# A change to a kernel

A Trainium2 kernel in raw Bass. Each change is traced through the code before it is run; then its result is given, and at the end why.

## The inputs

The reference program's inputs, by name, type and shape:

~~~text
L0_attn_x: float32 [1, 2048, 128]
L0_attn_Wq: float32 [128, 1024]
L0_attn_bq: float32 [1024]
L0_attn_Wk: float32 [128, 1024]
L0_attn_bk: float32 [1024]
L0_attn_Wv: float32 [128, 1024]
L0_attn_bv: float32 [1024]
L0_attn_Wo: float32 [1024, 128]
L0_attn_bo: float32 [128]
L0_ffn_gate_w: float32 [128, 8]
L0_ffn_w1: float32 [8, 128, 512]
L0_ffn_b1: float32 [8, 512]
L0_ffn_w2: float32 [8, 512, 128]
L0_ffn_b2: float32 [8, 128]
~~~

## The kernel

This version passes the check below. Parts that the changes do not touch are left out, as marked.

~~~python
import math
from contextlib import ExitStack
import numpy as np
import concourse.bass as bass
from concourse import mybir
ALU = mybir.AluOpType
ACT = mybir.ActivationFunctionType
F32 = mybir.dt.float32
F32R = mybir.dt.float32r
U32 = mybir.dt.uint32
P = 128
T, D = 2048, 128
H, DH = 16, 64
HD = H * DH
E, F = 8, 512
EPS = 1e-5
DEN_MIN = 1e-6
NC = T // P
SC = 4
NS = NC // SC
ST = SC * P
NP = H // 2
VW = DH + 1
CS = 2 * VW
GH = 4
NG = H // GH
FB = F // P
EJ = 2
QK_JOBS = 2 * NP
KN_JOBS = 2 * SC
BIG_JOBS = QK_JOBS + KN_JOBS
V_JOBS = 2 * SC
GROUPS = SC * NG
FRONT = []
# ... lines 35 to 41 left out
KT_DONE = NP
OT_AT, WO_AT, YT_AT, GATE_AT = ("qk", 2), ("qk", 4), ("qk", 11), ("qk", 14)
NORM_AFTER, YLOW_AFTER = 2, 5
def j_of(k):
    return sum(kind != "v" for kind, _ in FRONT[:k + 1])
STEPS = EJ * NS
def moe_block(nc, x, Wq, bq, Wk, bk, Wv, bv, Wo, bo, gate_w, w1, b1, w2, b2,
              c_rot, c_mask, c_ident, c_iota, out):
    with ExitStack() as ctx:
        def sb(name, shape, dt=F32):
            return ctx.enter_context(nc.sbuf_tensor(name, shape, dt))
        def sem(name):
            return ctx.enter_context(nc.semaphore(name))
        ps = ctx.enter_context(nc.psum_tensor("ps", [P, 8, 512], F32))
# ... lines 56 to 63 left out
        bcols = sb("bcols", [P, 2 * NP + E * FB])
# ... lines 65 to 69 left out
        ident = sb("ident", [P, P])
# ... lines 71 to 73 left out
        st6 = sb("st6", [P, NC, 6])
        rstd = sb("rstd", [P, NC + SC])
        veps = sb("veps", [P, NC])
        xh = sb("xh", [P, SC, D])
        xT_hi = sb("xT_hi", [P, ST], F32R)
        xT_lo = sb("xT_lo", [P, ST], F32R)
        qT = sb("qT", [P, NP, ST])
        kT = sb("kT", [P, NP, ST])
        kn = sb("kn", [P, SC, HD])
        w_in = [kn[:, k, :] for k in range(3)]
        vb = sb("vb", [P, 2, HD // 2])
        vcs = sb("vcs", [P, SC, H, 2, VW])
        cs4 = sb("cs4", [P, 2, SC])
        am = sb("am", [P, 2, 2, 2 * P])
        state = sb("state", [P, NP, CS])
        tc = sb("tc", [P, 2, 2, GH // 2, VW])
        tcs = sb("tcs", [P, 2, H, VW])
        rden = sb("rden", [P, 2, H])
# ... lines 92 to 102 left out
        yTall = sb("yTall", [P, 2, T], F32R)
# ... lines 104 to 108 left out
        holder = sb("holder", [P, 1])
        gap = sb("gap", [P, SC])
        th = sb("th", [P, SC])
        wts = sb("wts", [P, 2, SC])
        hot = sb("hot", [P, SC, E])
        comb = sb("comb", [P, SC, E])
        comb_all = sb("comb_all", [P, NC, E])
        combT = sb("combT", [E, SC, P])
        w1_in = sb("w1_in", [P, EJ, F])
        w1_hi = w_hi[0][:].rearrange("p (j f) -> p j f", j=EJ)
        w1_lo = w_lo[0][:].rearrange("p (j f) -> p j f", j=EJ)
        b1_now = sb("b1_now", [P, EJ * FB])
        w2_sb = sb("w2_sb", [P, EJ, FB, D])
        hT = qT[:].rearrange("p (a b) t -> p a b t", a=2)
        acc = x_sb
        x_in = [sem(f"x_in{k}") for k in range(NS)]
        c_in = sem("c_in")
        wl_in = [sem(f"wl_in{k}") for k in range(3)]
        brow_in = sem("brow_in")
        memsets = sem("memsets")
        bT_ps = sem("bT_ps")
        bT_ok = sem("bT_ok")
# ... lines 131 to 153 left out
        v_rot = sem("v_rot")
# ... lines 155 to 158 left out
        o_ps = sem("o_ps")
        tc_ok = sem("tc_ok")
        tcs_ok = sem("tcs_ok")
        st_ok = sem("st_ok")
# ... lines 163 to 174 left out
        yT_all = sem("yT_all")
# ... lines 176 to 178 left out
        comb_ok = sem("comb_ok")
        cT_ps = sem("cT_ps")
        cT_ok = sem("cT_ok")
        b2_ps = sem("b2_ps")
        acc0_ok = sem("acc0_ok")
        w1_load = [sem(f"w1_load{j}") for j in range(EJ)]
        w2_load = [sem(f"w2_load{j}") for j in range(EJ)]
        w1hi_ok = sem("w1hi_ok")
        w1lo_ok = sem("w1lo_ok")
        b1_ok = sem("b1_ok")
        h_ps = sem("h_ps")
        h_ok = sem("h_ok")
        y_ps = sem("y_ps")
        y_ok = sem("y_ok")
        stored = sem("stored")
        block = ctx.enter_context(nc.Block())
        f32 = lambda ap: ap.bitcast(F32)
        @block.sync
        def _(sp):
            xv = x.rearrange("a (c p) d -> p (a c) d", p=P)
            sp.dma_start(x_sb[:, 0:SC, :], xv[:, 0:SC, :]).then_inc(x_in[0], 16)
            sp.dma_start(w_in[1], Wk).then_inc(wl_in[1], 16)
            sp.dma_start(w_in[0], Wq).then_inc(wl_in[0], 16)
            sp.dma_start(w_in[2], Wv).then_inc(wl_in[2], 16)
            for k in range(1, NS):
                sp.dma_start(x_sb[:, k * SC:(k + 1) * SC, :], xv[:, k * SC:(k + 1) * SC, :]).then_inc(x_in[k], 16)
            sp.dma_start(wo_sb[:], Wo.rearrange("(b p) n -> p b n", p=P)).then_inc(c_in, 16)
            for j in range(EJ):
                sp.dma_start(w1_in[:, j, :], w1[j]).then_inc(w1_load[j], 16)
                sp.dma_start(w2_sb[:, j, :, :], w2[j].rearrange("(b p) d -> p b d", p=P)).then_inc(w2_load[j], 16)
            with sp.Fori(1, E // EJ) as i:
                for j in range(EJ):
                    sp.wait_ge(w1hi_ok, i * EJ + (j + 1 - EJ))
                    sp.wait_ge(w1lo_ok, i * EJ + (j + 1 - EJ))
                    sp.dma_start(w1_in[:, j, :], w1[bass.ds(i * EJ + j, 1), :, :].rearrange("e d f -> d (e f)")
                                 ).then_inc(w1_load[j], 16)
                    sp.wait_ge(y_ps, i * STEPS + (j + 1 - EJ) * NS)
                    sp.dma_start(w2_sb[:, j, :, :], w2[bass.ds(i * EJ + j, 1), :, :].rearrange("e (b p) d -> p (e b) d", p=P)
                                 ).then_inc(w2_load[j], 16)
            ov = out.rearrange("a (c p) d -> p (a c) d", p=P)
            for k in range(NS):
                sp.wait_ge(y_ok, E * NS - NS + k + 1)
                sp.dma_start(ov[:, k * SC:(k + 1) * SC, :], acc[:, k * SC:(k + 1) * SC, :]).then_inc(stored, 16)
            sp.wait_ge(stored, 16 * NS)
        @block.gpsimd
        def _(pool):
            pool.memset(neg_half[:], -0.5).then_inc(memsets, 1)
            pool.memset(state[:], 0.0).then_inc(memsets, 1)
            pool.memset(x_sb[:, NC:, :], 0.0).then_inc(memsets, 1)
            pool.memset(mv[:, NC:, :], 0.0).then_inc(memsets, 1)
            pool.memset(rstd[:, NC:], 0.0).then_inc(memsets, 1)
            pool.wait_ge(memsets, 5)
            for k in range(NS):
                pool.wait_ge(var1, k + 1)
                pool.tensor_tensor(rstd[:, k * SC:(k + 1) * SC], veps[:, k * SC:(k + 1) * SC],
                                   neg_half[:, 0:SC], ALU.pow).then_inc(rstd1_ok, 1)
            def normalise(i, c):
                pool.wait_ge(rden_ok, i * SC + c + 1)
                if c >= 2:
                    pool.wait_ge(oT_ps, i * 2 * SC + 2 * (c - 1))
                pool.tensor_tensor(on[:, c % 2, :, :], tcs[:, c % 2, :, 0:DH],
                                   rden[:, c % 2, :, None].broadcast_to([P, H, DH]), ALU.mult
                                   ).then_inc(on_ok, 1)
            def tail(i):
                pool.wait_ge(var2, i + 1)
                pool.tensor_tensor(rstd2[:], veps2[:], neg_half[:, 0:SC], ALU.pow).then_inc(rstd2_ok, 1)
                pool.wait_ge(yThi_ok, i + 1)
                pool.tensor_copy(yTall[:, 0, bass.ds(i * ST, ST)], f32(yT_hi[:])).then_inc(yT_all, 1)
                pool.wait_ge(yTlo_ok, i + 1)
                pool.tensor_copy(yTall[:, 1, bass.ds(i * ST, ST)], f32(yT_lo[:])).then_inc(yT_all, 1)
            for c in range(SC):
                normalise(0, c)
            with pool.Fori(1, NS) as i:
                tail(i - 1)
                for c in range(SC):
                    if c < 2:
                        pool.wait_ge(oT_ps, (i - 1) * 2 * SC + 2 * (c + SC - 1))
                    normalise(i, c)
            tail(NS - 1)
        @block.scalar
        def _(act):
            act.dma_start(brows[0:NP, :], bq.rearrange("(r p) -> r p", p=P)).then_inc(brow_in, 16)
            act.dma_start(brows[NP:2 * NP, :], bk.rearrange("(r p) -> r p", p=P)).then_inc(brow_in, 16)
            act.dma_start(brows[2 * NP:, :], b1.rearrange("e (b p) -> (e b) p", p=P)).then_inc(brow_in, 16)
            act.dma_start(ident[:], c_ident).then_inc(brow_in, 16)
            act.dma_start(rot[:], c_rot.rearrange("p (a c) -> p a c", a=2)).then_inc(c_in, 16)
            act.dma_start(mask[:], c_mask).then_inc(c_in, 16)
            act.dma_start(bv_all[:], bv.rearrange("(a n) -> a n", a=1).broadcast_to([P, HD])).then_inc(c_in, 16)
            act.dma_start(bo_all[:], bo.rearrange("(a n) -> a n", a=1).broadcast_to([P, D])).then_inc(c_in, 16)
            act.dma_start(gate_sb[:], gate_w).then_inc(c_in, 16)
            act.dma_start(b2_sb[:], b2).then_inc(c_in, 16)
            act.dma_start(iota[:], c_iota).then_inc(c_in, 16)
            act.wait_ge(memsets, 1)
            act.activation(warm[:], neg_half[:, 0:1], ACT.Gelu)
            for k in (1, 0, 2):
                act.wait_ge(wl_in[k], 16)
                act.activation(w_hi[k][:], w_in[k], ACT.Copy).then_inc(whi_ok, 1)
                if k == 1:
                    act.wait_ge(bT_ps, 1)
                    act.activation(bcols[:], ps[:, 7, 0:2 * NP + E * FB], ACT.Copy).then_inc(bT_ok, 1)
                    act.wait_ge(xT_ps, 1)
                    act.activation(xT_hi[:], ps[:, 6, :], ACT.Copy).then_inc(xThi_ok, 1)
            act.wait_ge(c_in, 16 * 8)
            act.activation(gate_hi[:], gate_sb[:], ACT.Copy).then_inc(whi_ok, 1)
            act.wait_ge(bT_ok, 1)
            def turn_out(i, c):
                for half in range(2):
                    act.wait_ge(oT_ps, i * 2 * SC + 2 * c + half + 1)
                    act.activation(oT[:, c % 2, half * 4:half * 4 + 4, :],
                                   ps[:, 6 + half, :].rearrange("p (a b) -> p a b", b=P), ACT.Copy
                                   ).then_inc(oT_ok, 1)
            def front(i, tail):
                for k, (kind, j) in enumerate(FRONT):
                    if kind == "qk":
                        dst = (kT if j < NP else qT)[:, j % NP, :]
                        col = (NP if j < NP else 0) + j % NP
                        act.wait_ge(big_ps, i * BIG_JOBS + j_of(k))
                        act.activation(dst, ps[:, (j_of(k) - 1) % 4, :], ACT.Relu, bias=bcols[:, col:col + 1]
                                       ).then_inc(big_ok, 1)
                    if kind == "kn":
                        act.wait_ge(big_ps, i * BIG_JOBS + j_of(k))
                        act.activation(kn[:, j // 2, (j % 2) * 512:(j % 2) * 512 + 512], ps[:, (j_of(k) - 1) % 4, :],
                                       ACT.Copy).then_inc(big_ok, 1)
                    if tail and (kind, j) == OT_AT:
                        turn_out(i - 1, SC - 1)
                    if tail and (kind, j) == YT_AT:
                        act.wait_ge(yT_ps, i)
                        act.activation(yT_hi[:], ps[:, 6, :], ACT.Copy).then_inc(yThi_ok, 1)
            def x_turned(i):
                act.wait_ge(xT_ps, i + 1)
                act.activation(xT_hi[:], ps[:, 6, :], ACT.Copy).then_inc(xThi_ok, 1)
            def comb_turned(i):
                act.wait_ge(cT_ps, i + 1)
                act.activation(combT[:], ps[0:E, 7, :].rearrange("p (a b) -> p a b", b=P), ACT.Copy).then_inc(cT_ok, 1)
            def attention(i, tail):
                for n in range(GROUPS):
                    c, g = n // NG, n % NG
                    act.wait_ge(o_ps, i * GROUPS + n + 1)
                    if n >= 2:
                        act.wait_ge(tcs_ok, i * GROUPS + n - 1)
                    act.activation(tc[:, n % 2, :, :, :],
                                   ps[:, 2 + 2 * (n % 2):4 + 2 * (n % 2), 0:2 * CS]
                                   .rearrange("p a (b s v) -> p a b s v", b=2, s=2)[:, :, :, 0, :],
                                   ACT.Copy, scale=cs4[:, 0, c:c + 1]).then_inc(tc_ok, 1)
                    if tail and n == 1:
                        act.wait_ge(gap_ok, i)
                        act.activation(th[:], gap[:], ACT.Tanh, scale=0.5).then_inc(th_ok, 1)
                    if tail and n == 3:
                        comb_turned(i - 1)
                    if g == 2 and c >= 1:
                        turn_out(i, c - 1)
                    if n == GROUPS - 2:
                        x_turned(i + 1)
            front(0, False)
            attention(0, False)
            with act.Fori(1, NS) as i:
                front(i, True)
                attention(i, True)
            turn_out(NS - 1, SC - 1)
            act.wait_ge(yT_ps, NS)
            act.activation(yT_hi[:], ps[:, 6, :], ACT.Copy).then_inc(yThi_ok, 1)
            act.wait_ge(gap_ok, NS)
            act.activation(th[:], gap[:], ACT.Tanh, scale=0.5).then_inc(th_ok, 1)
            comb_turned(NS - 1)
            with act.Fori(0, E // EJ) as i:
                act.activation(b1_now[:], bcols[:, bass.ds(i * EJ * FB + 2 * NP, EJ * FB)], ACT.Copy).then_inc(b1_ok, 1)
                act.wait_ge(b1_ok, i + 1)
                for j in range(EJ):
                    act.wait_ge(w1_load[j], i * 16 + 16)
                    act.activation(w1_hi[:, j, :], w1_in[:, j, :], ACT.Copy).then_inc(w1hi_ok, 1)
                for n in range(STEPS):
                    j = n // NS
                    if n >= 2:
                        act.wait_ge(y_ps, i * STEPS + n - 1)
                    for b in range(FB):
                        act.wait_ge(h_ps, (i * STEPS + n) * FB + b + 1)
                        bank = (n * FB + b) % 4
                        act.activation(hT[:, n % 2, b, :], ps[:, bank, :], ACT.Gelu,
                                       bias=b1_now[:, j * FB + b:j * FB + b + 1]).then_inc(h_ok, 1)
                act.wait_ge(h_ok, i * STEPS * FB + STEPS * FB)
        @block.vector
        def _(dve):
            def norm1_stats(k):
                dve.wait_ge(x_in[k], 16)
                for c in range(k * SC, (k + 1) * SC):
                    last = dve.bn_stats(st6[:, c, :], x_sb[:, c, :])
# ... lines 365 to 372 left out
            def normed(i):
                for c in range(SC):
                    dve.tensor_scalar(xh[:, c, :], x_sb[:, bass.ds(i * SC + c, 1), :].rearrange("p a d -> p (a d)"),
                                      mv[:, bass.ds(i * SC + c, 1), 0], rstd[:, bass.ds(i * SC + c, 1)],
                                      ALU.subtract, ALU.mult).then_inc(xh_ok, 1)
            def low_half(k, count):
                dve.wait_ge(whi_ok, count)
                dve.tensor_tensor(w_lo[k][:], w_in[k], f32(w_hi[k][:]), ALU.subtract).then_inc(wlo_ok, 1)
            def angles(i):
                dve.tensor_copy(cs4[:], rot[:, :, bass.ds(i * SC, SC)]).then_inc(cs_ok, 1)
            def x_low(i):
                dve.wait_ge(xThi_ok, i + 1)
                dve.tensor_tensor(xT_lo[:], ps[:, 6, :], f32(xT_hi[:]), ALU.subtract).then_inc(xTlo_ok, 1)
            def ones_columns(i):
                dve.wait_ge(cs_ok, i + 1)
# ... lines 388 to 430 left out
            def residual(i, c):
                dve.wait_ge(wo_ps, i * SC + c + 1)
                dve.tensor_tensor(x2[:, c, :], ps[:, 7, 0:D], x2[:, c, :], ALU.add).then_inc(x2_ok, 1)
# ... lines 434 to 447 left out
            def normed2(i):
                dve.wait_ge(rstd2_ok, i + 1)
                for c in range(SC):
                    last = dve.tensor_scalar(yh[:, c, :], x2[:, c, :], mv2[:, c, 0:1], rstd2[:, c:c + 1],
                                             ALU.subtract, ALU.mult)
                last.then_inc(yh_ok, 1)
            def y_low(i):
                dve.wait_ge(yThi_ok, i + 1)
                dve.tensor_tensor(yT_lo[:], ps[:, 6, :], f32(yT_hi[:]), ALU.subtract).then_inc(yTlo_ok, 1)
            def best_two(i):
# ... lines 458 to 464 left out
                dve.wait_ge(top_ok, i + 1)
                dve.tensor_tensor(gap[:], top[:, :, 0], top[:, :, 1], ALU.subtract).then_inc(gap_ok, 1)
                for c in range(SC):
                    last = dve.max_index(idx[:, c, :], top[:, c, :], lg[:, c, :])
# ... lines 469 to 471 left out
            def combine(i):
                dve.wait_ge(th_ok, i + 1)
                dve.tensor_scalar(wts[:, 0, :], th[:], 0.5, 0.5, ALU.mult, ALU.add)
                dve.tensor_scalar(wts[:, 1, :], th[:], -0.5, 0.5, ALU.mult, ALU.add).then_inc(wts_ok, 1)
                dve.wait_ge(wts_ok, i + 1)
                for c in range(SC):
                    dve.tensor_scalar(hot[:, c, :], iota[:], idxf[:, c, 1:2], wts[:, 1, c:c + 1],
                                      ALU.is_equal, ALU.mult)
                    last = dve.tensor_scalar(comb[:, c, :], iota[:], idxf[:, c, 0:1], wts[:, 0, c:c + 1],
                                             ALU.is_equal, ALU.mult)
                last.then_inc(hot_ok, 1)
                dve.wait_ge(hot_ok, i + 1)
                dve.tensor_tensor(comb[:], comb[:], hot[:], ALU.add).then_inc(comb_ok, 1)
                dve.wait_ge(comb_ok, i + 1)
                dve.tensor_copy(comb_all[:, bass.ds(i * SC, SC), :], comb[:])
            def open_sum(i):
                dve.wait_ge(b2_ps, i + 1)
                dve.tensor_tensor(acc[:, bass.ds(i * SC, SC), :], ps[:, 6, :].rearrange("p (c d) -> p c d", d=D),
                                  x2[:], ALU.add).then_inc(acc0_ok, 1)
            def open_residual(i):
                dve.tensor_tensor(x2[:], x_sb[:, bass.ds(i * SC, SC), :],
                                  bo_all[:, None, :].broadcast_to([P, SC, D]), ALU.add).then_inc(x2_open, 1)
            def attention(i, tail):
                for n in range(GROUPS + 1):
                    if n == GROUPS:
                        x_low(i + 1)
                    if tail and n == 6:
                        open_sum(i - 1)
                        dve.wait_ge(acc0_ok, i)
                    if n < GROUPS:
                        masked(i, n)
                    if n >= 1:
                        taken(i, n - 1)
                    if tail and n == 1:
                        best_two(i - 1)
                    if tail and n == 3:
                        combine(i - 1)
                    if not tail and 1 <= n < NS:
                        norm1_stats(n)
                    if n == 7:
                        open_residual(i)
                    if n == 2 * NG:
                        if not tail:
                            dve.wait_ge(rstd1_ok, NS)
                        normed(i + 1)
                    if n % NG == 1 and n > 2 * NG:
                        if n // NG == 2:
                            dve.wait_ge(x2_open, i + 1)
                        residual(i, n // NG - 2)
                residual(i, SC - 2)
# ... lines 522 to 528 left out
            dve.wait_ge(whi_ok, 4)
            dve.tensor_tensor(gate_lo[:], gate_sb[:], f32(gate_hi[:]), ALU.subtract).then_inc(wlo_ok, 1)
            angles(0)
            ones_columns(0)
# ... lines 533 to 541 left out
                    if m == NORM_AFTER:
                        norm2(i - 1)
                        normed2(i - 1)
                    if m == YLOW_AFTER:
                        y_low(i - 1)
                attention(i, True)
            norm2(NS - 1)
            normed2(NS - 1)
            y_low(NS - 1)
            best_two(NS - 1)
            combine(NS - 1)
            open_sum(NS - 1)
            dve.wait_ge(acc0_ok, NS)
            with dve.Fori(0, E // EJ) as i:
                for j in range(EJ):
                    dve.wait_ge(w1hi_ok, i * EJ + j + 1)
                    dve.tensor_tensor(w1_lo[:, j, :], w1_in[:, j, :], f32(w1_hi[:, j, :]), ALU.subtract
                                      ).then_inc(w1lo_ok, 1)
                for n in range(STEPS):
                    j, s = n // NS, n % NS
                    dve.wait_ge(y_ps, i * STEPS + n + 1)
                    for c in range(SC):
                        k = s * SC + c
                        last = dve.scalar_tensor_tensor(
                            out=acc[:, k, :], in0=ps[:, 6 + n % 2, c * D:(c + 1) * D],
                            scalar=comb_all[:, k, bass.ds(i * EJ + j, 1)], in1=acc[:, k, :],
                            op0=ALU.mult, op1=ALU.add)
                    last.then_inc(y_ok, 1)
        @block.tensor
        def _(pe):
            mm = pe.matmul
            def split3(o, a, b, part_a, part_b):
                mm(o, part_a(a[0]), part_b(b[0]), start=True, stop=False)
                mm(o, part_a(a[0]), part_b(b[1]), start=False, stop=False)
                return mm(o, part_a(a[1]), part_b(b[0]), start=False, stop=True)
            def turn_x(i):
# ... lines 578 to 580 left out
                last.then_inc(xT_ps, 1)
            def front(i, tail):
                pe.wait_ge(xThi_ok, i + 1)
                pe.wait_ge(xTlo_ok, i + 1)
                for k, (kind, j) in enumerate(FRONT):
                    if kind == "v":
                        if not tail and j == 0:
                            pe.wait_ge(whi_ok, 4)
                            pe.wait_ge(wlo_ok, 4)
                        if tail and j == 0:
                            pe.wait_ge(tcs_ok, i * GROUPS)
                        if j >= 2:
                            pe.wait_ge(v_add, i * V_JOBS + j - 1)
                        c, half = j // 2, j % 2
                        split3(ps[:, 4 + j % 2, :], (xT_hi, xT_lo), (w_hi[2], w_lo[2]),
                               lambda t: t[:, c * P:(c + 1) * P], lambda t: t[:, half * 512:half * 512 + 512]
                               ).then_inc(v_ps, 1)
                        continue
                    if j_of(k) > 4:
                        pe.wait_ge(big_ok, i * BIG_JOBS + j_of(k) - 4)
                    bank = ps[:, (j_of(k) - 1) % 4, :]
                    if kind == "qk":
                        if not tail and j == 0:
                            pe.wait_ge(bT_ok, 1)
                        if not tail and j % NP == 0:
                            pe.wait_ge(whi_ok, 1 + j // NP)
                            pe.wait_ge(wlo_ok, 1 + j // NP)
                        w, b = 1 if j < NP else 0, j % NP
                        split3(bank, (w_hi[w], w_lo[w]), (xT_hi, xT_lo),
                               lambda t: t[:, b * P:(b + 1) * P], lambda t: t[:]).then_inc(big_ps, 1)
                    else:
                        if j == 0:
                            pe.wait_ge(big_ok, i * BIG_JOBS + KT_DONE)
                        for q in range(4):
                            last = pe.transpose(bank[:, q * P:(q + 1) * P],
                                                kT[:, (j % 2) * 4 + q, j // 2 * P:(j // 2 + 1) * P], ident[:])
                        last.then_inc(big_ps, 1)
                    if tail and (kind, j) == OT_AT:
                        turn_out(i - 1, SC - 1)
                    if tail and (kind, j) == WO_AT:
                        project(i - 1, SC - 1)
                    if tail and (kind, j) == YT_AT:
                        turn_y(i - 1)
                    if tail and (kind, j) == GATE_AT:
                        gate(i - 1)
                pe.wait_ge(big_ok, i * BIG_JOBS + BIG_JOBS)
# ... lines 627 to 666 left out
            def turn_out(i, c):
                pe.wait_ge(on_ok, i * SC + c + 1)
                for half in range(2):
                    if half == 1 and c >= 1:
                        pe.wait_ge(x2_ok, i * SC + c)
                    for q in range(4):
                        pr = half * 4 + q
                        last = pe.transpose(ps[:, 6 + half, q * P:(q + 1) * P],
                                            on[:, c % 2, 2 * pr:2 * pr + 2, :].rearrange("p h d -> p (h d)"),
                                            ident[:])
                    last.then_inc(oT_ps, 1)
            def project(i, c):
                pe.wait_ge(oT_ok, i * 2 * SC + 2 * c + 2)
                for pr in range(NP):
                    last = mm(ps[:, 7, 0:D], oT[:, c % 2, pr, :], wo_sb[:, pr, :], start=(pr == 0), stop=(pr == NP - 1))
                last.then_inc(wo_ps, 1)
            def turn_y(i):
                pe.wait_ge(yh_ok, i + 1)
                for c in range(SC):
                    last = pe.transpose(ps[:, 6, c * P:(c + 1) * P], yh[:, c, :], ident[:])
                last.then_inc(yT_ps, 1)
# ... lines 688 to 694 left out
            def turn_comb(i):
                pe.wait_ge(comb_ok, i + 1)
                for c in range(SC):
                    last = pe.transpose(ps[0:E, 7, c * P:(c + 1) * P], comb[:, c, :], ident[:])
                last.then_inc(cT_ps, 1)
            def biases(i):
                pe.wait_ge(cT_ok, i + 1)
                for c in range(SC):
                    last = mm(ps[:, 6, c * D:(c + 1) * D], combT[:, c, :], b2_sb[:], start=True, stop=True)
                last.then_inc(b2_ps, 1)
            def attention(i, tail):
                for n in range(GROUPS + 1):
                    if n < GROUPS:
                        scores(i, n)
                    if n >= 1:
                        outputs(i, n - 1)
                    if tail and n == 4:
                        turn_comb(i - 1)
                    if tail and n == 5:
                        biases(i - 1)
                    if n % NG == 2 and n >= NG:
                        if n // NG == 1 and tail:
                            pe.wait_ge(acc0_ok, i)
                        turn_out(i, n // NG - 1)
                    if n % NG == 0 and n >= 2 * NG:
                        project(i, n // NG - 2)
                    if n == GROUPS - 1:
                        pe.wait_ge(oT_ok, i * 2 * SC + 2 * (SC - 1))
                        turn_x(i + 1)
# ... lines 724 to 726 left out
            turn_x(0)
            front(0, False)
            attention(0, False)
            with pe.Fori(1, NS) as i:
                front(i, True)
                attention(i, True)
            pe.wait_ge(xThi_ok, NS + 1)
            pe.wait_ge(xTlo_ok, NS + 1)
            turn_out(NS - 1, SC - 1)
            project(NS - 1, SC - 1)
            turn_y(NS - 1)
            gate(NS - 1)
            turn_comb(NS - 1)
            biases(NS - 1)
            pe.wait_ge(acc0_ok, NS)
            pe.wait_ge(yT_all, 2 * NS)
            with pe.Fori(0, E // EJ) as i:
                def hidden(n):
                    j, s = n // NS, n % NS
                    if s == 0:
                        pe.wait_ge(w1lo_ok, i * EJ + j + 1)
                        pe.wait_ge(w1hi_ok, i * EJ + j + 1)
                    for b in range(FB):
                        k = n * FB + b
                        if k >= 4:
                            pe.wait_ge(h_ok, i * STEPS * FB + k - 3)
                        split3(ps[:, k % 4, :], (w1_hi, w1_lo), (0, 1),
                               lambda t: t[:, j, b * P:(b + 1) * P], lambda t: yTall[:, t, s * ST:(s + 1) * ST]
                               ).then_inc(h_ps, 1)
                def down(n):
                    j = n // NS
                    pe.wait_ge(h_ok, (i * STEPS + n + 1) * FB)
                    if n % NS == 0:
                        pe.wait_ge(w2_load[j], i * 16 + 16)
                    if n >= 2:
                        pe.wait_ge(y_ok, i * STEPS + n - 1)
                    for c in range(SC):
                        for b in range(FB):
                            last = mm(ps[:, 6 + n % 2, c * D:(c + 1) * D], hT[:, n % 2, b, c * P:(c + 1) * P],
                                      w2_sb[:, j, b, :], start=(b == 0), stop=(b == FB - 1))
                    last.then_inc(y_ps, 1)
                for n in range(STEPS + 1):
                    if n < STEPS:
                        hidden(n)
                    if n >= 1:
                        down(n - 1)
                pe.wait_ge(y_ok, i * STEPS + STEPS)
_INS = ["L0_attn_x", "L0_attn_Wq", "L0_attn_bq", "L0_attn_Wk", "L0_attn_bk", "L0_attn_Wv", "L0_attn_bv",
        "L0_attn_Wo", "L0_attn_bo", "L0_ffn_gate_w", "L0_ffn_w1", "L0_ffn_b1", "L0_ffn_w2", "L0_ffn_b2"]
def shape_constants():
    angles = np.float32(math.pi / (2.0 * T)) * np.arange(T, dtype=np.float32)
    rot = np.stack([np.cos(angles), np.sin(angles)]).astype(np.float32)
    rot = np.ascontiguousarray(rot.reshape(2, NC, P).transpose(2, 0, 1).reshape(P, 2 * NC))
    mask = np.tile(np.triu(np.ones((P, P), np.float32)), (1, 2))
    iota = np.tile(np.arange(E, dtype=np.float32), (P, 1))
    return {"c_rot": rot, "c_mask": mask, "c_ident": np.eye(P, dtype=np.float32), "c_iota": iota}
def kernel(**inputs):
    import concourse.bacc as bacc
    from concourse.bass_utils import run_bass_kernel_spmd
    nc = bacc.Bacc("TRN2", target_bir_lowering=False, num_devices=1)
    arrays = {f"in_{name}": np.ascontiguousarray(inputs[name]) for name in _INS}
    arrays.update(shape_constants())
    args = [nc.dram_tensor(n, a.shape, mybir.dt.from_np(a.dtype), kind="ExternalInput").ap()
            for n, a in arrays.items()]
    out = nc.dram_tensor("out", (1, T, D), F32, kind="ExternalOutput").ap()
    moe_block(nc, *args, out)
    r = run_bass_kernel_spmd(nc, [arrays], core_ids=[0])
    return r.results[0]["out"]
~~~

## The check

Each version is built for the chip and then run in the instruction-level simulator with its race detector on. The run must end, and the outputs must be finite and agree with the reference within bounds. A version can fail by a data race, a semaphore race, a deadlock, NaN or inf, wrong values, a read of memory that it has not written, or a refusal by the build. The simulator fills memory that was never written with NaN and refuses most reads of bytes that still belong to an earlier tile.

## Change 1, to the kernel above

~~~diff
--- before.py
+++ after.py
@@ -45,8 +45,11 @@
 def j_of(k):
     return sum(kind != "v" for kind, _ in FRONT[:k + 1])
 STEPS = EJ * NS
+AHEAD = 3
+def step(n):
+    return n % STEPS // NS, n % NS
 def moe_block(nc, x, Wq, bq, Wk, bk, Wv, bv, Wo, bo, gate_w, w1, b1, w2, b2,
-              c_rot, c_mask, c_ident, c_iota, out):
+              c_rot, c_mask, c_ident, c_iota, out, rows):
     with ExitStack() as ctx:
         def sb(name, shape, dt=F32):
             return ctx.enter_context(nc.sbuf_tensor(name, shape, dt))
@@ -77,12 +80,9 @@
         xh = sb("xh", [P, SC, D])
         xT_hi = sb("xT_hi", [P, ST], F32R)
         xT_lo = sb("xT_lo", [P, ST], F32R)
-        qT = sb("qT", [P, NP, ST])
-        kT = sb("kT", [P, NP, ST])
-        kn = sb("kn", [P, SC, HD])
-        w_in = [kn[:, k, :] for k in range(3)]
-        vb = sb("vb", [P, 2, HD // 2])
-        vcs = sb("vcs", [P, SC, H, 2, VW])
+        attn = ExitStack()
+        def sb_attn(name, shape):
+            return attn.enter_context(nc.sbuf_tensor(name, shape, F32))
         cs4 = sb("cs4", [P, 2, SC])
         am = sb("am", [P, 2, 2, 2 * P])
         state = sb("state", [P, NP, CS])
@@ -112,15 +112,28 @@
         wts = sb("wts", [P, 2, SC])
         hot = sb("hot", [P, SC, E])
         comb = sb("comb", [P, SC, E])
-        comb_all = sb("comb_all", [P, NC, E])
         combT = sb("combT", [E, SC, P])
         w1_in = sb("w1_in", [P, EJ, F])
         w1_hi = w_hi[0][:].rearrange("p (j f) -> p j f", j=EJ)
         w1_lo = w_lo[0][:].rearrange("p (j f) -> p j f", j=EJ)
         b1_now = sb("b1_now", [P, EJ * FB])
-        w2_sb = sb("w2_sb", [P, EJ, FB, D])
-        hT = qT[:].rearrange("p (a b) t -> p a b t", a=2)
+        w2_in = sb("w2_in", [P, EJ, FB, D])
         acc = x_sb
+        qT = sb_attn("qT", [P, NP, ST])
+        kT = sb_attn("kT", [P, NP, ST])
+        kn = sb_attn("kn", [P, SC, HD])
+        w_in = [kn[:, k, :] for k in range(3)]
+        vb = sb_attn("vb", [P, 2, HD // 2])
+        vcs = sb_attn("vcs", [P, SC, H, 2, VW])
+        attn.close()
+        hT = sb("hT", [P, FB, ST])
+        hT_hi = sb("hT_hi", [P, 2, FB, ST], F32R)
+        hT_lo = sb("hT_lo", [P, 2, FB, ST], F32R)
+        w2_hi = sb("w2_hi", [P, EJ, FB, D], F32R)
+        w2_lo = sb("w2_lo", [P, EJ, FB, D], F32R)
+        comb_row = sb("comb_row", [P, EJ, T])
+        part = sb("part", [P, 2, ST])
+        accT = sb("accT", [P, T])
         x_in = [sem(f"x_in{k}") for k in range(NS)]
         c_in = sem("c_in")
         wl_in = [sem(f"wl_in{k}") for k in range(3)]
@@ -183,13 +196,25 @@
         acc0_ok = sem("acc0_ok")
         w1_load = [sem(f"w1_load{j}") for j in range(EJ)]
         w2_load = [sem(f"w2_load{j}") for j in range(EJ)]
+        comb_out = sem("comb_out")
+        comb_early = sem("comb_early")
+        comb_load = [sem(f"comb_load{j}") for j in range(EJ)]
+        w2hi_ok = sem("w2hi_ok")
+        w2lo_ok = sem("w2lo_ok")
         w1hi_ok = sem("w1hi_ok")
         w1lo_ok = sem("w1lo_ok")
         b1_ok = sem("b1_ok")
         h_ps = sem("h_ps")
         h_ok = sem("h_ok")
+        hhi_ok = sem("hhi_ok")
+        hlo_ok = sem("hlo_ok")
         y_ps = sem("y_ps")
-        y_ok = sem("y_ok")
+        part_ok = sem("part_ok")
+        accT_zero = sem("accT_zero")
+        accT_ok = sem("accT_ok")
+        accT_end = sem("accT_end")
+        back_ps = sem("back_ps")
+        out_ok = sem("out_ok")
         stored = sem("stored")
         block = ctx.enter_context(nc.Block())
         f32 = lambda ap: ap.bitcast(F32)
@@ -205,19 +230,32 @@
             sp.dma_start(wo_sb[:], Wo.rearrange("(b p) n -> p b n", p=P)).then_inc(c_in, 16)
             for j in range(EJ):
                 sp.dma_start(w1_in[:, j, :], w1[j]).then_inc(w1_load[j], 16)
-                sp.dma_start(w2_sb[:, j, :, :], w2[j].rearrange("(b p) d -> p b d", p=P)).then_inc(w2_load[j], 16)
+                sp.dma_start(w2_in[:, j, :, :], w2[j].rearrange("(b p) d -> p b d", p=P)).then_inc(w2_load[j], 16)
+            with sp.Fori(0, NS) as i:
+                sp.wait_ge(cT_ok, i + 1)
+                sp.dma_start(rows[:, bass.ds(i * ST, ST)], combT[:].rearrange("e c p -> e (c p)")
+                             ).then_inc(comb_out, 16)
+            sp.wait_ge(comb_out, 16 * NS)
+            for j in range(EJ):
+                sp.dma_start(comb_row[:, j, (NS - 1) * ST:], rows[j:j + 1, (NS - 1) * ST:].broadcast_to([P, ST])
+                             ).then_inc(comb_load[j], 16)
             with sp.Fori(1, E // EJ) as i:
                 for j in range(EJ):
                     sp.wait_ge(w1hi_ok, i * EJ + (j + 1 - EJ))
                     sp.wait_ge(w1lo_ok, i * EJ + (j + 1 - EJ))
                     sp.dma_start(w1_in[:, j, :], w1[bass.ds(i * EJ + j, 1), :, :].rearrange("e d f -> d (e f)")
                                  ).then_inc(w1_load[j], 16)
-                    sp.wait_ge(y_ps, i * STEPS + (j + 1 - EJ) * NS)
-                    sp.dma_start(w2_sb[:, j, :, :], w2[bass.ds(i * EJ + j, 1), :, :].rearrange("e (b p) d -> p (e b) d", p=P)
+                    sp.wait_ge(w2hi_ok, i * EJ + (j + 1 - EJ))
+                    sp.wait_ge(w2lo_ok, i * EJ + (j + 1 - EJ))
+                    sp.dma_start(w2_in[:, j, :, :], w2[bass.ds(i * EJ + j, 1), :, :].rearrange("e (b p) d -> p (e b) d", p=P)
                                  ).then_inc(w2_load[j], 16)
+                for j in range(EJ):
+                    sp.wait_ge(part_ok, i * STEPS + (j + 1 - EJ) * NS)
+                    sp.dma_start(comb_row[:, j, :], rows[bass.ds(i * EJ + j, 1), :].broadcast_to([P, T])
+                                 ).then_inc(comb_load[j], 16)
             ov = out.rearrange("a (c p) d -> p (a c) d", p=P)
             for k in range(NS):
-                sp.wait_ge(y_ok, E * NS - NS + k + 1)
+                sp.wait_ge(out_ok, k + 1)
                 sp.dma_start(ov[:, k * SC:(k + 1) * SC, :], acc[:, k * SC:(k + 1) * SC, :]).then_inc(stored, 16)
             sp.wait_ge(stored, 16 * NS)
         @block.gpsimd
@@ -254,7 +292,27 @@
                     if c < 2:
                         pool.wait_ge(oT_ps, (i - 1) * 2 * SC + 2 * (c + SC - 1))
                     normalise(i, c)
+            pool.wait_ge(o_ps, NS * GROUPS)
+            pool.memset(accT[:], 0.0).then_inc(accT_zero, 1)
+            pool.wait_ge(comb_out, 16 * (NS - 1))
+            pool.wait_ge(v_rot, NS * V_JOBS)
+            for j in range(EJ):
+                pool.dma_start(comb_row[:, j, 0:(NS - 1) * ST], rows[j:j + 1, 0:(NS - 1) * ST]
+                               .broadcast_to([P, (NS - 1) * ST])).then_inc(comb_early, 16)
             tail(NS - 1)
+            def add(i, n):
+                s = step(n)[1]
+                pool.wait_ge(part_ok, i * STEPS + n + 1)
+                pool.tensor_tensor(accT[:, s * ST:(s + 1) * ST], accT[:, s * ST:(s + 1) * ST],
+                                   part[:, n % 2, :], ALU.add).then_inc(accT_ok, 1)
+            pool.wait_ge(accT_zero, 1)
+            for n in range(AHEAD - 1):
+                add(0, n)
+            with pool.Fori(0, E // EJ - 1) as i:
+                for m in range(STEPS):
+                    add(i, m + AHEAD - 1)
+            for n in range(AHEAD - 1, NS):
+                add(E // EJ - 1, n)
         @block.scalar
         def _(act):
             act.dma_start(brows[0:NP, :], bq.rearrange("(r p) -> r p", p=P)).then_inc(brow_in, 16)
@@ -329,33 +387,55 @@
                         turn_out(i, c - 1)
                     if n == GROUPS - 2:
                         x_turned(i + 1)
+                if tail:
+                    act.wait_ge(comb_out, i * 16)
             front(0, False)
             attention(0, False)
             with act.Fori(1, NS) as i:
                 front(i, True)
                 attention(i, True)
+            def w1_high(i, j):
+                act.wait_ge(w1_load[j], i * 16 + 16)
+                act.activation(b1_now[:, j * FB:(j + 1) * FB],
+                               bcols[:, bass.ds((i * EJ + j) * FB + 2 * NP, FB)], ACT.Copy).then_inc(b1_ok, 1)
+                act.activation(w1_hi[:, j, :], w1_in[:, j, :], ACT.Copy).then_inc(w1hi_ok, 1)
+            def w2_high(i, j):
+                act.wait_ge(w2_load[j], i * 16 + 16)
+                act.activation(w2_hi[:, j, :, :], w2_in[:, j, :, :], ACT.Copy).then_inc(w2hi_ok, 1)
+            def hidden(i, n):
+                j = step(n)[0]
+                if n % NS == 0:
+                    act.wait_ge(b1_ok, i * EJ + n // NS + 1)
+                for b in range(FB):
+                    act.wait_ge(h_ps, (i * STEPS + n) * FB + b + 1)
+                    if n > 0:
+                        act.wait_ge(hlo_ok, (i * STEPS + n - 1) * FB + b + 1)
+                    act.activation(hT[:, b, :], ps[:, b, :], ACT.Gelu,
+                                   bias=b1_now[:, j * FB + b:j * FB + b + 1]).then_inc(h_ok, 1)
+            act.wait_ge(o_ps, NS * GROUPS)
+            w1_high(0, 0)
+            w2_high(0, 0)
+            hidden(0, 0)
             turn_out(NS - 1, SC - 1)
+            w1_high(0, 1)
+            hidden(0, 1)
             act.wait_ge(yT_ps, NS)
             act.activation(yT_hi[:], ps[:, 6, :], ACT.Copy).then_inc(yThi_ok, 1)
+            w2_high(0, 1)
+            hidden(0, 2)
             act.wait_ge(gap_ok, NS)
             act.activation(th[:], gap[:], ACT.Tanh, scale=0.5).then_inc(th_ok, 1)
             comb_turned(NS - 1)
-            with act.Fori(0, E // EJ) as i:
-                act.activation(b1_now[:], bcols[:, bass.ds(i * EJ * FB + 2 * NP, EJ * FB)], ACT.Copy).then_inc(b1_ok, 1)
-                act.wait_ge(b1_ok, i + 1)
-                for j in range(EJ):
-                    act.wait_ge(w1_load[j], i * 16 + 16)
-                    act.activation(w1_hi[:, j, :], w1_in[:, j, :], ACT.Copy).then_inc(w1hi_ok, 1)
-                for n in range(STEPS):
-                    j = n // NS
-                    if n >= 2:
-                        act.wait_ge(y_ps, i * STEPS + n - 1)
-                    for b in range(FB):
-                        act.wait_ge(h_ps, (i * STEPS + n) * FB + b + 1)
-                        bank = (n * FB + b) % 4
-                        act.activation(hT[:, n % 2, b, :], ps[:, bank, :], ACT.Gelu,
-                                       bias=b1_now[:, j * FB + b:j * FB + b + 1]).then_inc(h_ok, 1)
-                act.wait_ge(h_ok, i * STEPS * FB + STEPS * FB)
+            with act.Fori(0, E // EJ - 1) as i:
+                for m in range(STEPS):
+                    hidden(i, m + AHEAD)
+                    if m % NS == 1:
+                        w1_high(i + 1, m // NS)
+                    if m % NS == 2:
+                        act.wait_ge(y_ps, i * STEPS + (m // NS + 1) * NS)
+                        w2_high(i + 1, m // NS)
+            for n in range(AHEAD, STEPS):
+                hidden(E // EJ - 1, n)
         @block.vector
         def _(dve):
             def norm1_stats(k):
@@ -482,8 +562,6 @@
                 last.then_inc(hot_ok, 1)
                 dve.wait_ge(hot_ok, i + 1)
                 dve.tensor_tensor(comb[:], comb[:], hot[:], ALU.add).then_inc(comb_ok, 1)
-                dve.wait_ge(comb_ok, i + 1)
-                dve.tensor_copy(comb_all[:, bass.ds(i * SC, SC), :], comb[:])
             def open_sum(i):
                 dve.wait_ge(b2_ps, i + 1)
                 dve.tensor_tensor(acc[:, bass.ds(i * SC, SC), :], ps[:, 6, :].rearrange("p (c d) -> p c d", d=D),
@@ -545,28 +623,83 @@
                     if m == YLOW_AFTER:
                         y_low(i - 1)
                 attention(i, True)
+            def w1_low(i, j):
+                dve.wait_ge(w1hi_ok, i * EJ + j + 1)
+                dve.tensor_tensor(w1_lo[:, j, :], w1_in[:, j, :], f32(w1_hi[:, j, :]), ALU.subtract
+                                  ).then_inc(w1lo_ok, 1)
+            def w2_low(i, j):
+                dve.wait_ge(w2hi_ok, i * EJ + j + 1)
+                dve.tensor_tensor(w2_lo[:, j, :, :], w2_in[:, j, :, :], f32(w2_hi[:, j, :, :]), ALU.subtract
+                                  ).then_inc(w2lo_ok, 1)
+            def halves(i, n):
+                if n >= 2:
+                    dve.wait_ge(y_ps, i * STEPS + n - 1)
+                def low(b):
+                    dve.wait_ge(hhi_ok, (i * STEPS + n) * FB + b + 1)
+                    dve.tensor_tensor(hT_lo[:, n % 2, b, :], hT[:, b, :], f32(hT_hi[:, n % 2, b, :]), ALU.subtract
+                                      ).then_inc(hlo_ok, 1)
+                for b in range(FB):
+                    dve.wait_ge(h_ok, (i * STEPS + n) * FB + b + 1)
+                    dve.tensor_copy(hT_hi[:, n % 2, b, :], hT[:, b, :]).then_inc(hhi_ok, 1)
+                    if b:
+                        low(b - 1)
+                low(FB - 1)
+            def weigh(i, n, early=False, last=False):
+                j, s = step(n)
+                dve.wait_ge(y_ps, i * STEPS + n + 1)
+                if n >= 2 and not last:
+                    dve.wait_ge(accT_ok, i * STEPS + n - 1)
+                if last and s >= 2:
+                    dve.wait_ge(accT_end, s - 1)
+                if not early and s in (0, NS - 1):
+                    dve.wait_ge(comb_load[j], (i + n // STEPS) * 16 + 16)
+                dve.tensor_tensor(part[:, n % 2, :], ps[:, 4 + n % 2, :], comb_row[:, j, s * ST:(s + 1) * ST],
+                                  ALU.mult).then_inc(part_ok, 1)
+            def add_last(k):
+                dve.wait_ge(accT_ok, E * NS - NS)
+                dve.wait_ge(part_ok, E * NS - NS + k + 1)
+                dve.tensor_tensor(accT[:, k * ST:(k + 1) * ST], accT[:, k * ST:(k + 1) * ST],
+                                  part[:, k % 2, :], ALU.add).then_inc(accT_end, 1)
+            def store(k):
+                dve.wait_ge(back_ps, k + 1)
+                dve.tensor_tensor(acc[:, k * SC:(k + 1) * SC, :], ps[:, 6 + k % 2, :].rearrange("p (c d) -> p c d", d=D),
+                                  acc[:, k * SC:(k + 1) * SC, :], ALU.add).then_inc(out_ok, 1)
+            dve.wait_ge(o_ps, NS * GROUPS)
+            w1_low(0, 0)
+            w2_low(0, 0)
+            halves(0, 0)
+            w1_low(0, 1)
             norm2(NS - 1)
             normed2(NS - 1)
+            halves(0, 1)
             y_low(NS - 1)
+            w2_low(0, 1)
+            dve.wait_ge(comb_early, 16 * EJ)
+            halves(0, 2)
+            weigh(0, 0, early=True)
             best_two(NS - 1)
+            weigh(0, 1, early=True)
             combine(NS - 1)
             open_sum(NS - 1)
-            dve.wait_ge(acc0_ok, NS)
-            with dve.Fori(0, E // EJ) as i:
-                for j in range(EJ):
-                    dve.wait_ge(w1hi_ok, i * EJ + j + 1)
-                    dve.tensor_tensor(w1_lo[:, j, :], w1_in[:, j, :], f32(w1_hi[:, j, :]), ALU.subtract
-                                      ).then_inc(w1lo_ok, 1)
-                for n in range(STEPS):
-                    j, s = n // NS, n % NS
-                    dve.wait_ge(y_ps, i * STEPS + n + 1)
-                    for c in range(SC):
-                        k = s * SC + c
-                        last = dve.scalar_tensor_tensor(
-                            out=acc[:, k, :], in0=ps[:, 6 + n % 2, c * D:(c + 1) * D],
-                            scalar=comb_all[:, k, bass.ds(i * EJ + j, 1)], in1=acc[:, k, :],
-                            op0=ALU.mult, op1=ALU.add)
-                    last.then_inc(y_ok, 1)
+            with dve.Fori(0, E // EJ - 1) as i:
+                for m in range(STEPS):
+                    halves(i, m + AHEAD)
+                    weigh(i, m + AHEAD - 1)
+                    if m % NS == 1:
+                        w1_low(i + 1, m // NS)
+                    if m % NS == 2:
+                        w2_low(i + 1, m // NS)
+            for n in range(AHEAD - 1, STEPS):
+                if n + 1 < STEPS:
+                    halves(E // EJ - 1, n + 1)
+                if n > NS:
+                    add_last(n - NS - 1)
+                weigh(E // EJ - 1, n, last=n >= NS + 2)
+                if n > NS + 1:
+                    store(n - NS - 2)
+            add_last(NS - 1)
+            store(NS - 2)
+            store(NS - 1)
         @block.tensor
         def _(pe):
             mm = pe.matmul
@@ -730,47 +863,69 @@
             with pe.Fori(1, NS) as i:
                 front(i, True)
                 attention(i, True)
+            def hidden(i, n):
+                j, s = step(n)
+                if s == 0:
+                    pe.wait_ge(w1hi_ok, i * EJ + n // NS + 1)
+                    pe.wait_ge(w1lo_ok, i * EJ + n // NS + 1)
+                for b in range(FB):
+                    if n > 0:
+                        pe.wait_ge(h_ok, (i * STEPS + n - 1) * FB + b + 1)
+                    split3(ps[:, b, :], (w1_hi, w1_lo), (0, 1),
+                           lambda t: t[:, j, b * P:(b + 1) * P], lambda t: yTall[:, t, s * ST:(s + 1) * ST]
+                           ).then_inc(h_ps, 1)
+            def down(i, n):
+                j, s = step(n)
+                if s == 0:
+                    pe.wait_ge(w2hi_ok, i * EJ + n // NS + 1)
+                    pe.wait_ge(w2lo_ok, i * EJ + n // NS + 1)
+                if n >= 2:
+                    pe.wait_ge(part_ok, i * STEPS + n - 1)
+                o = ps[:, 4 + n % 2, :]
+                for b in range(FB):
+                    pe.wait_ge(hlo_ok, (i * STEPS + n) * FB + b + 1)
+                    mm(o, w2_hi[:, j, b, :], hT_hi[:, n % 2, b, :], start=(b == 0), stop=False)
+                    mm(o, w2_hi[:, j, b, :], hT_lo[:, n % 2, b, :], start=False, stop=False)
+                    last = mm(o, w2_lo[:, j, b, :], hT_hi[:, n % 2, b, :], start=False, stop=(b == FB - 1))
+                last.then_inc(y_ps, 1)
+            def turn_back(k):
+                if k >= 2:
+                    pe.wait_ge(out_ok, k - 1)
+                pe.wait_ge(accT_end, k + 1)
+                for c in range(SC):
+                    last = pe.transpose(ps[:, 6 + k % 2, c * D:(c + 1) * D],
+                                        accT[:, k * ST + c * P:k * ST + (c + 1) * P], ident[:])
+                last.then_inc(back_ps, 1)
+            pe.wait_ge(tcs_ok, NS * GROUPS)
+            pe.wait_ge(st_ok, NS * GROUPS)
+            pe.wait_ge(yT_all, 2 * (NS - 1))
+            hidden(0, 0)
             pe.wait_ge(xThi_ok, NS + 1)
             pe.wait_ge(xTlo_ok, NS + 1)
             turn_out(NS - 1, SC - 1)
+            hidden(0, 1)
             project(NS - 1, SC - 1)
+            down(0, 0)
             turn_y(NS - 1)
+            hidden(0, 2)
             gate(NS - 1)
+            down(0, 1)
             turn_comb(NS - 1)
             biases(NS - 1)
+            pe.wait_ge(yT_all, 2 * NS)
+            with pe.Fori(0, E // EJ - 1) as i:
+                for m in range(STEPS):
+                    hidden(i, m + AHEAD)
+                    down(i, m + AHEAD - 1)
             pe.wait_ge(acc0_ok, NS)
-            pe.wait_ge(yT_all, 2 * NS)
-            with pe.Fori(0, E // EJ) as i:
-                def hidden(n):
-                    j, s = n // NS, n % NS
-                    if s == 0:
-                        pe.wait_ge(w1lo_ok, i * EJ + j + 1)
-                        pe.wait_ge(w1hi_ok, i * EJ + j + 1)
-                    for b in range(FB):
-                        k = n * FB + b
-                        if k >= 4:
-                            pe.wait_ge(h_ok, i * STEPS * FB + k - 3)
-                        split3(ps[:, k % 4, :], (w1_hi, w1_lo), (0, 1),
-                               lambda t: t[:, j, b * P:(b + 1) * P], lambda t: yTall[:, t, s * ST:(s + 1) * ST]
-                               ).then_inc(h_ps, 1)
-                def down(n):
-                    j = n // NS
-                    pe.wait_ge(h_ok, (i * STEPS + n + 1) * FB)
-                    if n % NS == 0:
-                        pe.wait_ge(w2_load[j], i * 16 + 16)
-                    if n >= 2:
-                        pe.wait_ge(y_ok, i * STEPS + n - 1)
-                    for c in range(SC):
-                        for b in range(FB):
-                            last = mm(ps[:, 6 + n % 2, c * D:(c + 1) * D], hT[:, n % 2, b, c * P:(c + 1) * P],
-                                      w2_sb[:, j, b, :], start=(b == 0), stop=(b == FB - 1))
-                    last.then_inc(y_ps, 1)
-                for n in range(STEPS + 1):
-                    if n < STEPS:
-                        hidden(n)
-                    if n >= 1:
-                        down(n - 1)
-                pe.wait_ge(y_ok, i * STEPS + STEPS)
+            for n in range(AHEAD - 1, STEPS):
+                if n + 1 < STEPS:
+                    hidden(E // EJ - 1, n + 1)
+                down(E // EJ - 1, n)
+                if n > NS + 1:
+                    turn_back(n - NS - 2)
+            turn_back(NS - 2)
+            turn_back(NS - 1)
 _INS = ["L0_attn_x", "L0_attn_Wq", "L0_attn_bq", "L0_attn_Wk", "L0_attn_bk", "L0_attn_Wv", "L0_attn_bv",
         "L0_attn_Wo", "L0_attn_bo", "L0_ffn_gate_w", "L0_ffn_w1", "L0_ffn_b1", "L0_ffn_w2", "L0_ffn_b2"]
 def shape_constants():
@@ -789,6 +944,7 @@
     args = [nc.dram_tensor(n, a.shape, mybir.dt.from_np(a.dtype), kind="ExternalInput").ap()
             for n, a in arrays.items()]
     out = nc.dram_tensor("out", (1, T, D), F32, kind="ExternalOutput").ap()
-    moe_block(nc, *args, out)
+    rows = nc.dram_tensor("rows", (E, T), F32).ap()
+    moe_block(nc, *args, out, rows)
     r = run_bass_kernel_spmd(nc, [arrays], core_ids=[0])
     return r.results[0]["out"]
~~~

### Trace

1. Diff in order.
- Constants: `AHEAD`, `step(n)`, and DRAM `rows`.
- SBUF: `qT, kT, kn, vb, vcs` go into `attn`, which is closed; `hT, hT_hi, hT_lo, w2_hi, w2_lo, comb_row, part, accT` follow. `comb_all` goes and `w2_sb` becomes `w2_in`.
- Semaphores: comb, w2, h-half, part, accT, back and out; `y_ok` goes.
- sync: `combT` to `rows`, `rows` broadcast into `comb_row`, reload waits changed, store on `out_ok`.
- gpsimd: memset of `accT`, two early loads, `add`.
- scalar: `comb_out` wait per block, w1/w2 high parts, `hidden`, interleaved tail.
- vector: `comb_all` copy gone; `halves`, `weigh`, `add_last`, `store`.
- tensor: `hidden` in banks 0-3, `down` in 4-5, `turn_back` in 6-7.
- Host: `rows` of (8, 2048).

2. Overlay, bytes from the start of the freed area.
- Old: qT 0-16384, kT to 32768, kn to 49152, vb to 53248, vcs to 86528.
- New: hT 0-8192, hT_hi to 24576, hT_lo to 40960, w2_hi to 45056, w2_lo to 49152, comb_row to 65536, part to 69632, accT to 77824.
- 77824 is below 86528, so the new set fits in the freed area. Closing returns the space while handles keep their addresses, as far as the printed code shows.

3. Can a new write hit live attention data? Scalar, vector and gpsimd each run `wait_ge(o_ps, NS * GROUPS)` (64) before their first new write. Scalar writes `w2_hi` over kn straight after it. Whether the last kn read precedes the last o_ps increment is inside `outputs`, which is left out. Matmuls complete in program order per the Trainium skill's TensorE page, so a state matmul issued before the o_ps one is covered. vb lies under comb_row; the early load also has `wait_ge(v_rot, NS * V_JOBS)`. The last-quarter load follows cT_ok 4, downstream of all that. No printed conflict.

4. comb path. Sync trip i waits cT_ok i+1 and stores combT into rows. Could combT be overwritten mid-store, or comb_out mix increments? Scalar's `act.wait_ge(comb_out, i * 16)` ends block i, and `comb_turned(i)` comes later: trip 1 waits 16, trip 3 waits 48. DMA k+1 cannot start before DMA k's full 16. Hence gpsimd's 48 means exactly three stores, and sync's 64 all four. Early loads read columns 0-1535, disjoint from the fourth store.

5. comb_row readers. `weigh(0,0)` and `weigh(0,1)` follow comb_early 32, both early DMAs. n=2 reads an early quarter; n=3 waits comb_load[0] >= 16; n=4 waits comb_load[1] >= 16. Reload i=1, j=0 waits part_ok 4, so n=0..3 are read and the first load has landed; j=1 waits 8. n=8 waits comb_load[0] >= 32. In the last group n=3 waits 64, equal to one first load plus three reloads. Counts close.

6. Tail order, looking for a cycle.
- PE hidden(0,0) needs w1hi/w1lo 1 and yT_all 6 (blocks 0-2 copied).
- Scalar hidden(0,0) feeds `halves(0,0)`; PE then runs turn_out, and scalar turns it out and does w1_high(0,1).
- PE hidden(0,1) needs h_ok 1..4; project frees the vector engine's norm2; down(0,0) needs hlo 4, already made.
- normed2 needs gpsimd `tail(3)`, behind comb_out 48, v_rot and o_ps, all earlier.
- Scalar hidden(0,1) needs hlo 1..4, then yT_ps from turn_y. halves(0,1), y_low and w2_low(0,1) follow.
- halves(0,2) needs y_ps 1 and hidden(0,2), which precedes gate on PE.
- weigh(0,1) needs down(0,1), after gate; best_two comes before it on the vector queue. combine needs th, which scalar makes after hidden(0,2). turn_comb and biases follow. The printed lines have no cycle.

7. Steady loop, i=0, m=0: hidden(3), down(2), halves(3), weigh(2), add(2).
- hT is single: scalar waits hlo of n-1 at the same b, and `low` itself waited hhi, so both readers are finished.
- hT_hi/hT_lo slot n%2: halves(3) waits y_ps 2, so down(1) is done.
- Bank 4+n%2: down(n) waits part_ok n-1, so weigh(n-2) has read it. Banks 0-3 are guarded per b by h_ok.
- part slot: weigh(n) waits accT_ok n-1.
Eight steps is even, so parity holds between trips.

8. Weights. w1_high(1,0) runs at m=1 after hidden(4), whose h_ps shows PE finished n<=3; that PE work waited on h_ok of step 3, so the old biases are also consumed. b1_ok: n=4 needs 2, n=8 needs 3, n=4 of trip 1 needs 4; all match. w2_high(1,0) at m=2 waits y_ps 4. Sync reloads w1_in/w2_in only after both split counts, 1 and 2 at i=1. Sync's part_ok waits of 4 and 8 are met without needing any load queued behind them.

9. accT. Adds: 2 + 3*8 + 2 = 28 = `E * NS - NS`. Are gpsimd adds to one slice ordered? add(n) waits part_ok n+1, which required accT_ok n-1, so add(n-4) is complete. The memset has accT_zero. Last group: weigh(5) waits accT_ok 29-1=28; add_last(0) waits part_ok 29 and accT_ok 28; weigh(6) waits accT_end 1, weigh(7) waits 2. Correct slots.

10. End. At n=6 PE does turn_back(0) on accT_end 1, and vector store(0). At n=7 add_last(2) precedes store(1); then add_last(3), store(2), store(3). turn_back(2) waits out_ok 1 and accT_end 3, both met. Is the removed vector wait on acc0_ok missed? PE waits `acc0_ok, NS` before turn_back, and back_ps carries it; this also frees bank 6. Bank 7's combT read was closed by cT_ok in biases.

11. Legality and values. Gpsimd touches only SBUF; each weigh or store has one PSUM input in fp32. down gives [D, tokens] = w2^T h with 512 columns in one bank, accumulation opened at b=0 and closed at b=3. rows columns are i*512+c*128+p, matching yTall and x_sb's (c p) order. b2 remains in biases. The split keeps the high-low products; the copies to F32R round before the subtraction, as the other splits do.

12. Weighing. No printed line yields a fault. The riskiest access is scalar's early `w2_hi` write over kn, closed by `act.wait_ge(o_ps, NS * GROUPS)` provided the hidden `outputs` signals last. Remaining doubt rests there and on allocator reuse. A pass is the forecast.

Verdict before the run: it passes the check (chance of passing: 75 in 100).

### Result

The version passed the check.

## Why change 1 passed

A near version deadlocked:

~~~text
DeadlockException: Deadlock detected!
simulate(): machine quiescent with 44 timeline(s) still parked — deadlock:
  core 0 I-1814: parked on SemWait { wait: SyncWait { sync_type: semaphore, id: 171, ant_name: Some("comb_load0"), wait_mode: sem_ge_imm, wait_value: Some(16), wait_reg: None }, receive_overhead_ns: 7 }
  core 0 I-245: parked on SemWait { wait: SyncWait { sync_type: semaphore, id: 183, ant_name: Some("part_ok"), wait_mode: sem_ge_imm, wait_value: Some(1), wait_reg: None }, receive_overhead_ns: 35 }
[cut]
~~~

From that version to this one:

~~~diff
--- before.py
+++ after.py
@@ -366,8 +366,6 @@
                 act.wait_ge(xT_ps, i + 1)
                 act.activation(xT_hi[:], ps[:, 6, :], ACT.Copy).then_inc(xThi_ok, 1)
-            def comb_turned(i, first=False):
+            def comb_turned(i):
                 act.wait_ge(cT_ps, i + 1)
-                if not first:
-                    act.wait_ge(comb_out, i * 16)
                 act.activation(combT[:], ps[0:E, 7, :].rearrange("p (a b) -> p a b", b=P), ACT.Copy).then_inc(cT_ok, 1)
             def attention(i, tail):
@@ -390,4 +388,6 @@
                     if n == GROUPS - 2:
                         x_turned(i + 1)
+                if tail:
+                    act.wait_ge(comb_out, i * 16)
             front(0, False)
             attention(0, False)
@@ -645,5 +645,5 @@
                         low(b - 1)
                 low(FB - 1)
-            def weigh(i, n, last=False):
+            def weigh(i, n, early=False, last=False):
                 j, s = step(n)
                 dve.wait_ge(y_ps, i * STEPS + n + 1)
@@ -652,5 +652,5 @@
                 if last and s >= 2:
                     dve.wait_ge(accT_end, s - 1)
-                if s == 0:
+                if not early and s in (0, NS - 1):
                     dve.wait_ge(comb_load[j], (i + n // STEPS) * 16 + 16)
                 dve.tensor_tensor(part[:, n % 2, :], ps[:, 4 + n % 2, :], comb_row[:, j, s * ST:(s + 1) * ST],
@@ -677,7 +677,7 @@
             dve.wait_ge(comb_early, 16 * EJ)
             halves(0, 2)
-            weigh(0, 0)
+            weigh(0, 0, early=True)
             best_two(NS - 1)
-            weigh(0, 1)
+            weigh(0, 1, early=True)
             combine(NS - 1)
             open_sum(NS - 1)
@@ -695,5 +695,5 @@
                 if n > NS:
                     add_last(n - NS - 1)
-                weigh(E // EJ - 1, n, n >= NS + 2)
+                weigh(E // EJ - 1, n, last=n >= NS + 2)
                 if n > NS + 1:
                     store(n - NS - 2)
~~~

The easiest place to break is the first `weigh` in the vector tail. `weigh(0, 0, early=True)` stands before `best_two(NS - 1)` and `combine(NS - 1)`. The last quarter of `comb_row` needs `combine(3)`: it makes `comb_ok` 4, then `turn_comb`, `comb_turned`, `cT_ok` 4, the fourth store, `comb_out` 64 and only then the load that raises `comb_load[0]`.

In the near version `weigh` had `if s == 0:` and plain `weigh(0, 0)`, so it waited for `comb_load[0]` at 16 on the queue that had yet to run `combine(3)`: a closed cycle. The message fits: I-1814 parked on `comb_load0` at 16 is likely that wait. I-245 on `part_ok` at 1 is likely gpsimd's `add(0, 0)`, since the tensor engine stops earlier, at `turn_comb`.

Now `if not early and s in (0, NS - 1):` skips the wait for n=0; n=1 had none under the old condition either, since its s is 1. Both read only columns 0 to 1023, loaded under `dve.wait_ge(comb_early, 16 * EJ)`. The added `NS - 1` makes n=3, the first reader of the late quarter, wait for 16, after `combine(3)`. The deciding rule comes from the code: a queue in order must not wait for a result of its own later instruction.

The trace in hindsight. The forecast was right. Steps 4 and 5 decide it: `comb_early` 32 covers n=0 and n=1, and n=3 waits 16. Step 6 walks the tail and finds no cycle, but never says that a `comb_load[0]` wait in `weigh(0,0)` would make one. Step 12 ranks the `w2_hi` write as riskiest instead.

Step 3 is false in "Scalar writes `w2_hi` over kn straight after it": `w1_high(0, 0)` comes between; the order against `o_ps` is unharmed. The byte totals 86528 and 77824, the 28 adds and the `b1_ok`, `y_ps` and `accT_end` values recount correctly.

Step 3 rests on left-out `outputs`, step 2 on allocator reuse. The pass settles both doubts in the simulator only; the chip was not run.

To carry over. When work is moved ahead of the tail that produces its operand, follow each new wait back through loads, stores and engines to see whether it depends on a later instruction of the same queue. Where the operand is loaded in parts, check that the first reader of each part waits for that part's load.
